# A change to a kernel

A Trainium2 kernel in raw Bass. Each change is traced through the code before it is run; then its result is given, and at the end why.

## The inputs

The reference program's inputs, by name, type and shape:

~~~text
L0_attn_x: float32 [4, 1024, 256]
L0_attn_Wq_down: float32 [256, 1024]
L0_attn_Wk_down: float32 [256, 1024]
L0_attn_Wv_down: float32 [256, 1024]
L0_attn_Wq_up_c: float32 [64, 8]
L0_attn_Wq_up_e: float32 [64, 8]
L0_attn_Wk_up_c: float32 [64, 8]
L0_attn_Wk_up_e: float32 [64, 8]
L0_attn_Wv_up: float32 [64, 16]
L0_attn_Wc: float32 [256, 256]
L0_ffn_gate_weight: float32 [8, 256]
L0_ffn_gate_up_proj: float32 [8, 512, 256]
L0_ffn_down_proj: float32 [8, 256, 256]
L0_ffn_similarity_matrix: float32 [8, 8]
~~~

## The kernel

This version passes the check below. Parts that the changes do not touch are left out, as marked.

~~~python
from contextlib import ExitStack
import numpy as np
import concourse.bass as bass
import concourse.mybir as mybir
F32 = mybir.dt.float32
F32R = mybir.dt.float32r
BF16 = mybir.dt.bfloat16
I32 = mybir.dt.int32
U32 = mybir.dt.uint32
ALU = mybir.AluOpType
ACT = mybir.ActivationFunctionType
AX = mybir.AxisListType
P = 128
# ... lines 14 to 16 left out
class Shapes:
    def __init__(self, x, gate_up, H=16):
        self.B, self.T, self.C = x.shape
        self.N = self.B * self.T
        self.NT = self.N // P
        self.E, f2, _ = gate_up.shape
# ... lines 23 to 28 left out
        self.H = H
        self.DH = self.C // H
# ... lines 31 to 33 left out
        self.engine, self.sem, self.n = engine, sem, 0
# ... lines 35 to 38 left out
class Route:
    def __init__(self, nc, sh, name, ctx, sem, FROM, weight, slot_u, block_expert, begin, started, oh_lo, consts):
        NT, E, NB = sh.NT, sh.E, sh.NB
        sb = lambda n, s, d=F32: ctx.enter_context(nc.sbuf_tensor(f"{name}_{n}", s, d))
        ps = lambda n, s: ctx.enter_context(nc.psum_tensor(f"{name}_{n}", s, F32))
        self.sh, self.FROM, self.weight, self.slot_u, self.block_expert = sh, FROM, weight, slot_u, block_expert
        self.consts, self.NQ, self.CH = consts, len(FROM) - 1, 2 * NT // 8
        self.G = G = max(b - a for a, b in zip(FROM, FROM[1:]))
# ... lines 47 to 50 left out
        self.count, self.carry = sb("count", [P, NT, E], BF16), sb("carry", [P, self.NQ + 1, G, E], BF16)
        self.eq, self.cand, self.rest = (sb(n, [P, G, E]) for n in ("eq", "cand", "rest"))
        self.least, self.top = sb("least", [P, G]), [sb(f"top{k}", [P, NT]) for k in range(2)]
        self.some, self.firsts = sb("some", [P, E]), sb("firsts", [P, E])
        self.mine = sb("mine", [P, G, 2, E])
# ... lines 56 to 71 left out
        assert G * E <= self.TOT and self.ONE + NT // 2 * E <= 512
# ... lines 73 to 87 left out
    def ranks(self, pe, q):
        E, NQ, count, carry, H = self.sh.E, self.NQ, self.count, self.carry, self.sh.NT // 2
        ones_b, upper_b = self.consts["ones_b"], self.consts["upper_b"]
# ... lines 91 to 99 left out
        if q == NQ - 1:
            pe.matmul(self.psR[q][:, self.TOT:self.TOT + E], ones_b[:, :], carry[:, NQ, 0, :], start=True, stop=True)
            for i in range(2):
                m = pe.matmul(self.psR[q][:, self.ONE:self.ONE + H * E], ones_b[:, :], self.oh[:, H * i:H * i + H, 0, :],
# ... lines 104 to 117 left out
    def partitions(self, act, i):
        act.wait_ge(self.hi_made, i + 1)
        tp = self.oh_tp[i % 3]
        act.activation(tp[:, :, 1, :], tp[:, :, 0, :], ACT.Copy, scale=self.consts["p_idx"][:, 0:1]).then_inc(self.p_made, 1)
    def prepare(self, dve, T):
        E, iota_e = self.sh.E, self.consts["iota_e"]
# ... lines 124 to 126 left out
    def choose(self, dve, T, q, k, source):
# ... lines 128 to 130 left out
        T(dve.tensor_reduce(self.top[k][:, at], source, AX.X, ALU.max))
        T(dve.tensor_tensor(self.eq[:, 0:n, :], source, over_e(self.top[k][:, at]), ALU.is_equal))
        T(dve.scalar_tensor_tensor(self.cand[:, 0:n, :], self.eq[:, 0:n, :], -float(E), over_t(self.consts["iota_e8"][:, :]),
                                   ALU.mult, ALU.add))
        T(dve.tensor_reduce(self.least[:, 0:n], self.cand[:, 0:n, :], AX.X, ALU.min))
        T(dve.tensor_tensor(self.oh[:, at, k, :], over_t(self.consts["iota_e"][:, :]), over_e(self.least[:, 0:n]), ALU.is_equal))
    def choices(self, dve, T, q, lg):
# ... lines 138 to 143 left out
        T(dve.tensor_reduce(self.some[:, :], c.rearrange("p t e -> p e t"), AX.X, ALU.add))
        T(dve.tensor_tensor(self.carry[:, q + 1, :, :], self.carry[:, q, :, :],
                            self.some[:, :].unsqueeze(1).to_broadcast([P, self.G, E]), ALU.add))
        dve.engine_nop().then_inc(self.counted, 1)
    def place(self, dve, T, q):
# ... lines 149 to 152 left out
        T(dve.tensor_reduce(self.rank[:, at, :], self.mine[:, 0:n, :, :], AX.X, ALU.add))
# ... lines 154 to 158 left out
    def low_places(self, dve, q):
        sh = self.sh
        for t in range(self.FROM[q], self.FROM[q + 1]):
            for k in range(2):
                m = dve.tensor_scalar(self.low(2 * t + k), self.consts["iota_fb"][:, :], self.lo[:, t, k:k + 1],
                                      float(sh.Y0 // P + t + sh.NT * k), ALU.is_equal, ALU.mult)
        m.then_inc(self.lo_made, 1)
    def block_places(self, dve, i):
        NB = self.sh.NB
# ... lines 168 to 170 left out
        dve.tensor_tensor(self.oh_tp[i % 3][:, :, 0, :], self.consts["iota_b"][:, :].unsqueeze(1).to_broadcast([P, 8, NB]),
# ... lines 172 to 175 left out
    def begins(self, dve, T):
# ... lines 177 to 183 left out
        T(dve.tensor_reduce(self.starts[:, :], self.eqs[:, :, :], AX.X, ALU.add))
    def shift(self, dve, T):
        NT, E = self.sh.NT, self.sh.E
        T(dve.tensor_tensor(self.begin.rearrange("p t k e -> p (t k) e"), self.oh[:, :, :, :].rearrange("p t k e -> p (t k) e"),
                            self.starts[:, :].unsqueeze(1).to_broadcast([P, 2 * NT, E]), ALU.mult))
        T(dve.tensor_reduce(self.begun[:, :, :], self.begin, AX.X, ALU.add))
        T(dve.tensor_tensor(self.hi[:, :, :], self.hi[:, :, :], self.begun[:, :, :], ALU.add))
    def similar(self, dve, T):
        E, H = self.sh.E, self.sh.NT // 2
# ... lines 193 to 195 left out
        T(dve.tensor_reduce(self.firsts[:, :], self.psR[self.NQ - 1][:, self.ONE:self.ONE + H * E].rearrange("p (t e) -> p e t", e=E),
                            AX.X, ALU.add))
# ... lines 198 to 201 left out
        T(dve.tensor_reduce(self.best[:, :], self.simm[:, :, :], AX.X, ALU.max))
        T(dve.tensor_tensor(self.eqs[:, :, :], self.simm[:, :, :], by_e(self.best[:, :]), ALU.is_equal))
        T(dve.scalar_tensor_tensor(self.moved[:, :, :], self.eqs[:, :, :], -float(E), by_j(self.consts["iota_e8"][:, :]),
                                   ALU.mult, ALU.add))
    def slots(self, dve, T):
# ... lines 207 to 211 left out
        T(dve.scalar_tensor_tensor(e[:, :], a, 0.0, self.consts["slot_id"][:, :], ALU.is_equal, ALU.mult))
# ... lines 213 to 218 left out
    def experts(self, dve, T):
        E, NB, iota_e, goal, use = self.sh.E, self.sh.NB, self.consts["iota_e"], self.goal, self.use
        T(dve.tensor_reduce(self.best_j[:, :], self.moved[:, :, :], AX.X, ALU.min))
# ... lines 222 to 226 left out
        T(dve.tensor_tensor(goal[:, :], goal[:, :], iota_e[:, :], ALU.add))
        dve.tensor_copy(self.step[:, 0:1], goal[:, 0:1])
        T(dve.tensor_tensor(self.step[:, 1:], goal[:, 1:], goal[:, 0:E - 1], ALU.subtract))
        T(dve.tensor_tensor(self.started, self.consts["iota_b"][:, :].unsqueeze(2).to_broadcast([P, NB, E]),
                            self.starts[:, :].unsqueeze(1).to_broadcast([P, NB, E]), ALU.is_ge))
        T(dve.tensor_tensor(self.started, self.started, self.step[:, :].unsqueeze(1).to_broadcast([P, NB, E]), ALU.mult))
        T(dve.tensor_reduce(self.be_f[:, :], self.started, AX.X, ALU.add))
        T(dve.tensor_copy(self.block_expert[:, :], self.be_f[:, :]))
    def weights(self, dve, T):
        w = self.weight
        dve.wait_ge(self.odds_done, 1)
        T(dve.tensor_scalar(self.weigh[:, :], self.odds[:, :], 1.0, None, ALU.add))
        T(dve.reciprocal(self.weigh[:, :], self.weigh[:, :]))
# ... lines 240 to 246 stand in the diff
    LAST = 2 * sh.B - 1
    BY_POOL = NG - 1
    with ExitStack() as ctx:
        sb = lambda n, s, d=F32: ctx.enter_context(nc.sbuf_tensor(f"{name}_{n}", s, d))
        room = [0]
        def part(width):
            room[0] += width
            return lent.whole[:, room[0] - width:room[0]]
        raw, wide = part(T), part(T)
        at = room[0]
        part(4 * CC * HALF)
        y_hi, y_lo = ([lent.place(f"{name}_{n}{j}", [CC, HALF], at + (2 * i + j) * CC * HALF, F32R) for j in range(2)]
                      for i, n in enumerate(("y_hi", "y_lo")))
        own = Area(nc, ctx, f"{name}_own", NT * P // 2)
        oh_lo = [own.place(f"{name}_oh_lo0", [NT * P], 0, BF16), lent.place(f"{name}_oh_lo1", [NT * P], at, BF16)]
# ... lines 262 to 267 left out
        psW = ctx.enter_context(nc.psum_tensor(f"{name}_psW", [P, W, 512], F32))
        psQ = ctx.enter_context(nc.psum_tensor(f"{name}_psQ", [P, 512], F32))
        route = Route(nc, sh, name, ctx, sem, (0, NT // 2, NT), weight, slot_u, block_expert, raw[:, 0:2 * NT * E], wide[:, 0:NB * E],
                      [a[:, :] for a in oh_lo], consts)
# ... lines 272 to 278 left out
        cols = lambda g: slice((g % 2) * HALF, (g % 2 + 1) * HALF)
        rows = lambda g: Y[g // 4][:, g // 2 % 2, :, cols(g)]
        first = H * (LAST // 2) + H // 2 * (LAST % 2)
        heads_of = slice(first, first + H // 2)
        GU, DN = 2 * sh.F * CC * E, C * CC * E
        with nc.Block(f"{name}_gate") as block:
            @block.sync
            def _(sp):
                def gate_up(i):
                    k, at = i // 8, slice(i % 8 * GU // 8, (i % 8 + 1) * GU // 8)
                    sp.dma_start(wgu[k][:, at].bitcast(F32), wg_d[k, :, at]).then_inc(gu_in, 16)
                def down(k, i):
                    at = slice(i * DN // 4, (i + 1) * DN // 4)
                    sp.dma_start(wdn[k][:, at].bitcast(F32), wd_d[k, :, at]).then_inc(dn_in, 16)
# ... lines 293 to 308 stand in the diff
                for i in range(4):
                    down(0, i)
                for h in range(4):
                    store(h)
                sp.wait_ge(yhi_done, NG)
                sp.wait_ge(dlo_done, NG - BY_POOL)
                for i in range(4):
                    down(1, i)
                for h in range(4, NG):
                    store(h)
                for j in range(RX):
                    sp.wait_ge(xn_out[j], 16 * len(range(j, NG, RX)))
                sp.wait_ge(wg_in, 16 * 4)
                sp.wait_ge(gu_in, 16 * 12)
# ... lines 323 to 343 left out
            def _(act):
# ... lines 345 to 350 left out
                def deviate(i):
                    at = slice(NT // 2 * i, NT // 2 * (i + 1))
                    act.wait_ge(squared, NT // 2 * (i + 1))
                    act.activation(std[:, at], squares[:, at], ACT.Sqrt, bias=consts["eps"][:, 0:1], scale=1.0 / C
                                   ).then_inc(std_done, 1)
                def square(g):
                    act.wait_ge(x_done, 2 * g + 2)
                    act.wait_ge(lg_done, 2 * g + 2)
                    for t in range(W * g, W * g + W):
                        if t >= 2:
                            act.wait_ge(squared, t - 1)
                        act.activation(psQ[:, t % 2 * C:t % 2 * C + C], X[:, t, :], ACT.Square, bias=lg[:, t, E:E + 1],
                                       accum_out=squares[:, t:t + 1]).then_inc(squared, 1)
                def normal(h):
# ... lines 365 to 367 left out
                    for a in range(W):
                        t = W * h + a
                        act.activation(XN[h % RX][:, a, :], X[:, t, :], ACT.Identity, bias=shift[:, t:t + 1],
# ... lines 371 to 394 left out
            def _(pool):
# ... lines 396 to 400 left out
                def scaled(q, z):
                    at = slice(q * HALF + z * HALF // 2, q * HALF + (z + 1) * HALF // 2)
                    y = Y[LAST // 4][:, LAST // 2 % 2, LAST % 2, q * HALF:(q + 1) * HALF]
# ... lines 404 to 418 left out
                for b, rows_b in enumerate(xg):
                    pool.indirect_dma_start(rows_b[:, :], None, xn_d[:, :],
                                            bass.IndirectOffsetOnAxis(ap=slot_u[:, b, 0:1], axis=0)).then_inc(gathered[b], 16)
            @block.vector
            def _(dve):
# ... lines 424 to 428 left out
                def add(g):
                    for u in range(2):
# ... lines 431 to 433 left out
                        dve.tensor_tensor(X[:, at, :], psW[:, 2 * u:2 * u + 2, 0:C], X[:, at, :], ALU.add).then_inc(x_done, 1)
# ... lines 435 to 472 left out
def first_gate(nc, sh, name, sem, X, weight, middle, x_d, xt_d, gate_d, sim_d, gu_d, dn_d, xn_d, wgu, wdn, slot_u, block_expert,
               spare, consts, xg, gathered):
    NT, E, C, F, CC, NB = sh.NT, sh.E, sh.C, sh.F, sh.CC, sh.NB
# ... lines 476 to 479 left out
    with ExitStack() as ctx:
        sb = lambda n, s, d=F32: ctx.enter_context(nc.sbuf_tensor(f"{name}_{n}", s, d))
        ps = lambda n, s: ctx.enter_context(nc.psum_tensor(f"{name}_{n}", s, F32))
        room = [0]
        def part(width):
            room[0] += width
            return spare[:, room[0] - width:room[0]]
# ... lines 487 to 498 left out
        route = Route(nc, sh, name, ctx, sem, (0, NT // 2, NT), weight, slot_u, block_expert,
                      lg_flat[:, 0:2 * NT * E], lg_flat[:, 0:NB * E], [xt_flat.bitcast(BF16)[:, i * NT * P:(i + 1) * NT * P] for i in range(2)], consts)
# ... lines 501 to 511 left out
        def parts(e):
            half = ng // 2
            for i in range(2):
                at = slice(e * ng + i * half, e * ng + (i + 1) * half)
                yield [w[:, at] for w in wgu]
# ... lines 517 to 523 left out
        with nc.Block(f"{name}_gate") as block:
            @block.sync
            def _(sp):
                def weights(e):
                    sp.dma_start(wgu[1][:, e * ng:(e + 1) * ng].bitcast(F32).rearrange("p (c f) -> p c f", c=CC),
# ... lines 529 to 531 left out
                def load(h):
                    at = slice(W * h, W * h + W)
                    sp.dma_start(X[:, at, :], x_t[:, at, :]).then_inc(x_in[h], 16)
# ... lines 535 to 538 left out
                def store(h):
                    src, made, landed, _, n = row(h)
                    sp.wait_ge(made, n)
# ... lines 542 to 566 left out
            def _(pe):
                def score(h):
# ... lines 569 to 571 left out
                    for c in range(CC):
                        m = pe.matmul(psL[h % 2][0:E, :], middle[:, c, 0:E], xT[h % RT][:, c, :], start=c == 0, stop=c == CC - 1)
                    m.then_inc(scored, 1)
                def back(h):
                    q = route.batch_of(W * h)
                    pe.wait_ge(lgt_done, h + 1)
                    for t in range(W):
                        at = (W * h + t - route.FROM[q]) * E
                        m = pe.transpose(logits[q][:, at:at + E], lgT[h % 2][:, t * P:(t + 1) * P],
                                         consts["ident"][0:E, 0:E])
                    m.then_inc(lg_done, 1)
                pe.wait_ge(gate_in, 16)
                for c in range(CC):
                    m = pe.matmul(psM[:, 0:E], consts["ones"][:, :], gate_w[:, c, :], start=c == 0, stop=c == CC - 1)
# ... lines 586 to 597 left out
            def _(act):
                def deviate(i):
                    at = slice(NT // 2 * i, NT // 2 * (i + 1))
                    act.wait_ge(var_done, NT // 2 * (i + 1))
                    act.activation(std[:, at], mv[:, at, 1], ACT.Sqrt, bias=consts["eps"][:, 0:1]).then_inc(std_done, 1)
                def normal(h):
                    dst, made, landed, before, _ = row(h)
# ... lines 605 to 607 left out
                    for a in range(W):
                        t = W * h + a
                        act.activation(dst[:, a, :], X[:, t, :], ACT.Identity, bias=shift[:, t:t + 1],
                                       scale=rstd[:, t:t + 1]).then_inc(made, 1)
# ... lines 612 to 645 left out
            def _(pool):
# ... lines 647 to 656 left out
                for b, rows in enumerate(xg):
                    pool.indirect_dma_start(rows[:, :], None, xn_d[:, :],
                                            bass.IndirectOffsetOnAxis(ap=slot_u[:, b, 0:1], axis=0)).then_inc(gathered[b], 16)
            @block.vector
            def _(dve):
                T = Seq(dve, route.dvs).then
                def measure(h):
                    dve.wait_ge(x_in[h], 16)
                    for t in range(W * h, W * h + W):
                        dve.bn_stats(stats[:, t, :], X[:, t, :]).then_inc(stat_done, 1)
# ... lines 667 to 677 left out
                def normal(h):
                    dst, made, landed, before, _ = row(h)
                    if before:
                        dve.wait_ge(landed, 16 * before)
                    for a in range(W):
                        t = W * h + a
                        dve.tensor_scalar(dst[:, a, :], X[:, t, :], rstd[:, t:t + 1], shift[:, t:t + 1], ALU.mult, ALU.add
                                          ).then_inc(made, 1)
# ... lines 686 to 689 left out
                dve.memset(middle[:, :, E:sh.M], -1.0 / C)
                dve.wait_ge(summed, 1)
                dve.wait_ge(gate_in, 16)
                dve.scalar_tensor_tensor(middle[:, :, 0:E], psM[:, 0:E].unsqueeze(1).to_broadcast([P, CC, E]), -1.0 / C,
# ... lines 694 to 719 left out
def moe(nc, sh, name, gate, X, weight, out_d, xn_d, ys_d, wgu, wdn, consts, out_done, early, w_d):
    NT, E, C, F, CC, NB = sh.NT, sh.E, sh.C, sh.F, sh.CC, sh.NB
    ctx = ExitStack()
    with ctx:
        sb = lambda n, s, d=F32: ctx.enter_context(nc.sbuf_tensor(f"{name}_{n}", s, d))
        held = []
        def sem(n):
            held.append(nc.alloc_semaphore(f"{name}_{n}"))
            return held[-1]
        slot_u = sb("slot_u", [P, NB, 2], U32)
        block_expert = sb("block_expert", [P, NB], I32)
        R = 4
        xg = [sb(f"xg{j}", [P, C]) for j in range(R)]
# ... lines 733 to 735 left out
        gathered, stored = ([sem(f"{n}{j}") for j in range(R)] for n in ("gathered", "stored"))
        saved = sem("saved") if early is not None else None
        gate(sem, slot_u, block_expert, xg, gathered)
        with ExitStack() as c1:
            sb1 = lambda n, s, d=F32: c1.enter_context(nc.sbuf_tensor(f"{name}_{n}", s, d))
            ps1 = lambda n, s, d=F32: c1.enter_context(nc.psum_tensor(f"{name}_{n}", s, d))
            sem1 = lambda n: c1.enter_context(nc.semaphore(f"{name}_{n}"))
# ... lines 743 to 750 left out
            with nc.Block(f"{name}_experts") as block:
                if early is not None:
                    @block.sync
                    def _(sp):
                        early.load(sp, h_done)
                        n = 0
                        for src, dst, width in ((wgu, w_d[0], CC * 2 * F), (wdn, w_d[1], 2 * CC * C)):
# ... lines 758 to 765 left out
                def _(pool):
                    def gather(b):
                        pool.wait_ge(x_turned, b - R + 1)
                        pool.indirect_dma_start(xg[b % R][:, :], None, xn_d[:, :],
                                                bass.IndirectOffsetOnAxis(ap=slot_u[:, b, 0:1], axis=0)
                                                ).then_inc(gathered[b % R], 16)
                    def scatter(b):
                        pool.wait_ge(y_copied, b + 1)
                        pool.indirect_dma_start(ys_d[:, :], bass.IndirectOffsetOnAxis(ap=slot_u[:, b, 1:2], axis=0),
# ... lines 775 to 783 left out
                def _(pe):
# ... lines 785 to 793 left out
                    def turn_x(b):
                        pe.wait_ge(gathered[b % R], 16 * (b // R + 1))
                        for c in range(CC):
                            m = pe.transpose(psX[b % 2][:, c, :], xg[b % R][:, c * P:(c + 1) * P], consts["ident"][:, :])
                        m.then_inc(x_turned, 1)
                    def gate_and_up(b):
                        if b not in expert:
                            expert[b] = pe.value_load(block_expert[0:1, b:b + 1], min_val=0, max_val=E - 1)
# ... lines 802 to 804 left out
                        three(psG[b % 2][:, :], x_hi[b % 2], x_lo[b % 2], wgu, expert[b] * (CC * 2 * F), 2 * F
                              ).then_inc(gu_done, 1)
                    def turn_h(b):
                        pe.wait_ge(h_done, b + 1)
                        for c in range(CC):
                            m = pe.transpose(psH[b % 2][:, c, :], h[b % 2][:, c * P:(c + 1) * P], consts["ident"][:, :])
# ... lines 811 to 819 left out
                    for b in range(NB + 2):
# ... lines 821 to 824 left out
                        if b + 1 < NB:
                            expert[b + 1] = pe.value_load(block_expert[0:1, b + 1:b + 2], min_val=0, max_val=E - 1)
# ... lines 827 to 852 left out
                def _(dve):
# ... lines 854 to 857 left out
                    if early is not None:
                        early.clear(dve)
# ... lines 860 to 872 left out
        if out_d is None:
            return held
        with ExitStack() as c1:
            sb1 = lambda n, s, d=F32: c1.enter_context(nc.sbuf_tensor(f"{name}_{n}", s, d))
            sem1 = lambda n: c1.enter_context(nc.semaphore(f"{name}_{n}"))
            R, W = 3, 4
# ... lines 879 to 884 left out
            y_t = ys_d[sh.Y0:sh.Y0 + 2 * sh.N, :].rearrange("(k t p) c -> k p t c", k=2, p=P)
            block = c1.enter_context(nc.Block(f"{name}_combine"))
            @block.vector
            def _(dve):
                for t in range(NT):
                    g, j, a = t // W, t // W % R, t % W
                    row = X[:, t, :]
                    if a == 0:
                        dve.wait_ge(got[j], 32 * (g // R + 1))
                    dve.scalar_tensor_tensor(half[t % 2][:, :], yg[0][j][:, a, :], weight[:, 0, t:t + 1], row,
                                             ALU.mult, ALU.add).then_inc(half_done, 1)
                    dve.wait_ge(half_done, t + 1)
                    dve.scalar_tensor_tensor(row, yg[1][j][:, a, :], weight[:, 1, t:t + 1], half[t % 2][:, :],
                                             ALU.mult, ALU.add).then_inc(o_done, 1)
            @block.sync
            def _(sp):
# ... lines 901 to 907 left out
                for g in range(NG):
                    sp.wait_ge(o_done, W * g + W)
                    sp.dma_start(out_t[:, W * g:W * g + W, :], X[:, W * g:W * g + W, :]).then_inc(out_done, 16)
                    if g + R < NG:
                        fetch(g + R)
                sp.wait_ge(out_done, 16 * NG)
HALF = 512
# ... lines 915 to 917 left out
class AttentionWeights:
    def __init__(self, nc, sh, ctx):
        sb = lambda n, s, d=F32: ctx.enter_context(nc.sbuf_tensor(f"a_{n}", s, d))
# ... lines 921 to 933 left out
class Area:
    def __init__(self, nc, ctx, name, words):
        self.nc, self.words = nc, words
        self.whole = ctx.enter_context(nc.sbuf_tensor(name, [P, words], F32))
# ... lines 938 to 940 left out
class Early:
    def __init__(self, nc, sh, ctx, spare, w_d, up_d, wc_d, rope_d):
        self.sh, self.w_d, self.up_d, self.wc_d, self.rope_d = sh, w_d, up_d, wc_d, rope_d
        size = sh.H // 2 * sh.C
        self.down = [spare[:, w * size:(w + 1) * size].rearrange("p (r c) -> p r c", c=sh.C) for w in range(3)]
        at = 3 * size
        self.up = spare[:, at:at + 6 * sh.DH].rearrange("p (w d) -> p w d", w=3)
        at += 6 * sh.DH
        self.wc, self.wct = (spare[:, a:a + sh.CC * sh.C].rearrange("p (c n) -> p c n", c=sh.CC) for a in (at, at + sh.CC * sh.C))
        at += 2 * sh.CC * sh.C
        self.rope = spare[:, at:at + 2 * sh.T].rearrange("p (a t) -> p a t", a=2)
        sem = lambda n: ctx.enter_context(nc.semaphore(f"early_{n}"))
# ... lines 953 to 956 left out
    def load(self, sp, passed):
        DH = self.sh.DH
        for n, w in enumerate((1, 0, 2)):
            sp.wait_ge(passed, 4 * n + 4)
            sp.dma_start(self.down[w][:, :, :], self.w_d[w].rearrange("(r p) c -> p r c", p=P)).then_inc(self.down_in[w], 16)
        sp.wait_ge(passed, 16)
        sp.dma_start(self.rope[:, :, :], self.rope_d.rearrange("a p t -> p a t")).then_inc(self.rope_in, 16)
        for tile, src in zip((self.wc, self.wct), self.wc_d):
            sp.dma_start(tile[:, :, :], src.rearrange("(c p) n -> p c n", p=P)).then_inc(self.wc_in, 16)
        sp.wait_ge(self.up_clear, 1)
        for w in (1, 0, 2):
            for h in range(2):
                at = h * DH
                for piece in self.up_d[w]:
# ... lines 971 to 977 stand in the diff
        VP = [area.place(f"a_VP{b}", [sh.T // P, sh.H, sh.DH + 1], area.WGU1 + b * size)
              for b in range(sh.B - 1)] + [own]
# ... lines 980 to 986 stand in the diff
    ident, w_c, lx = consts["ident"], made.w_c, made.lx
    assert PER == 4 and CC == 2
    with ExitStack() as ctx:
        sb = lambda n, s, d=F32: ctx.enter_context(nc.sbuf_tensor(f"p_{n}", s, d))
        sem = lambda n: ctx.enter_context(nc.semaphore(f"p_{n}"))
        two = lambda n, s, d=F32: [sb(f"{n}{j}", s, d) for j in range(2)]
        ALL = ("ke", "qe", "kc", "qc")
        rope, wc, wct, up, down = early.rope, early.wc, early.wct, early.up, early.down
        w_eff = [sb(f"w_eff{k}", [P, CC, 4 * C + E], F32R) for k in range(2)]
        size = PER * C
        assert CC * HALF == size and 4 * HALF == 2 * size
        place = lambda n, i, s, d=F32: area.place(f"p_{n}", s, i * size if i < 8 else area.WDN + (i - 8) * size, d)
        yg = [[place(f"yg{k}{j}", 8 + NF * k + j, [PER, C]) for j in range(NF)] for k in range(2)]
        XN, part0 = ([place(f"{n}{j}", i + j, [PER, C]) for j in range(2)] for n, i in (("XN", 14), ("part", 0)))
        x_hi, x_lo = ([place(f"{n}{j}", i + j, [CC, HALF], F32R) for j in range(2)] for n, i in (("x_hi", 2), ("x_lo", 4)))
        last = place("last", 6, [4, HALF], F32R)
# ... lines 1003 to 1005 left out
        kept = [spare[:, i * HALF:(i + 1) * HALF].bitcast(F32R) for i in range(12)] + [last[:, i, :] for i in range(4)]
        hi, lo = ({k: [kept[4 * i + 2 * s + j] for j in range(2)] for i, k in enumerate(ALL)} for s in range(2))
        es, t1 = ({k: sb(f"{n}_{k}", [P, HALF]) for k in ("ke", "qe")} for n in ("es", "t1"))
        used = len(VP[:-1]) * sh.T // P * H * (DH + 1)
        t2 = {k: area.place(f"p_t2_{k}", [HALF], area.WGU1 + used + i * HALF) for i, k in enumerate(("ke", "qe"))}
        psT = [ctx.enter_context(nc.psum_tensor(f"p_psT{c}", [P, HALF], F32)) for c in range(CC)]
        psP = [ctx.enter_context(nc.psum_tensor(f"p_psP{j}", [P, HALF], F32)) for j in range(4)]
        psV = [ctx.enter_context(nc.psum_tensor(f"p_psV{u}", [P, HALF], F32)) for u in range(2)]
        fold_ps = [[psP[0], psP[1]], [psP[2], psP[3]], [psV[0], psV[1]]]
        up_in, wc_in, rope_in, down_in = early.up_in, early.wc_in, early.rope_in, early.down_in
# ... lines 1016 to 1024 left out
        y_t = ys_d[sh.Y0:sh.Y0 + 2 * sh.N, :].rearrange("(k t p) c -> k p t c", k=2, p=P)
        FOLDS = [(w, c) for w in (1, 0, 2) for c in range(CC)]
        def fold(n):
# ... lines 1028 to 1032 left out
            return (src.rearrange("p (g k d) -> p k g d", g=H, k=2), made.scale if w == 0 else 1.0,
                    [k[:, c, base:base + 2 * P].rearrange("p (k g d) -> p k g d", k=2, g=H) for k in w_eff])
        nc.clear_and_free_semaphores(held)
        with nc.Block("project") as block:
            @block.sync
            def _(sp):
# ... lines 1039 to 1043 left out
                def store(k, g):
                    j, b, at = g % 2, g // 2, (g % 2) * HALF
                    D = KD if k[0] == "k" else QD
                    for part, tile in enumerate((hi, lo)):
                        row = part * DH + (DH // 2 if k[1] == "e" else 0)
                        sp.dma_start(D[b * H:(b + 1) * H, row:row + DH // 2, at:at + HALF],
# ... lines 1050 to 1070 left out
            def _(pe):
# ... lines 1072 to 1094 left out
                for c in range(CC):
                    for n in range(CC):
                        m = pe.matmul(psT[0][:, c * M:(c + 1) * M], wct[:, n, c * P:(c + 1) * P], middle[:, n, :],
# ... lines 1098 to 1122 left out
            def _(act):
                def first(g):
# ... lines 1125 to 1127 left out
                    for a in range(PER):
                        t = PER * g + a
                        act.activation(part0[g % 2][:, a, :], yg[0][g % NF][:, a, :], ACT.Copy, scale=weight[:, 0, t:t + 1]
                                       ).then_inc(part_done, 1)
                def deviate(g):
                    act.wait_ge(var_done, PER * (g + 1))
                    act.activation(std[:, g, :], mv[g % 2][:, :, 1], ACT.Sqrt, bias=consts["eps"][:, 0:1]
                                   ).then_inc(std_done, 1)
                def normal(g):
# ... lines 1137 to 1139 left out
                    for a in range(PER):
                        act.activation(XN[g % 2][:, a, :], X[:, PER * g + a, :], ACT.Identity, bias=shift[g % 2][:, a:a + 1],
# ... lines 1142 to 1159 left out
                def value_out(g, a):
                    n = PER * g + a
                    act.wait_ge(v_made, n + 1)
                    act.activation(VP[g // 2][:, PER * (g % 2) + a, :, 0:DH], psV[n % 2][:, 0:C].rearrange("p (h d) -> p h d", h=H),
                                   ACT.Copy).then_inc(v_out, 1)
                    act.activation(lx[:, n, 0:E], psV[n % 2][:, C:C + E], ACT.Copy, scale=std[:, g, a:a + 1]).then_inc(v_out, 1)
                for k in range(CC):
                    act.activation(w_eff[0][:, k, 4 * C:4 * C + E], middle[:, k, 0:E], ACT.Copy).then_inc(ghi_done, 1)
# ... lines 1168 to 1189 left out
                act.wait_ge(ones, len(VP))
# ... lines 1191 to 1208 left out
            def _(dve):
                def combine(g):
                    j = g % 2
                    dve.wait_ge(xs_done, g + 1)
                    for a in range(PER):
                        t = PER * g + a
                        dve.scalar_tensor_tensor(X[:, t, :], yg[1][g % NF][:, a, :], weight[:, 1, t:t + 1], X[:, t, :],
                                                 ALU.mult, ALU.add).then_inc(x_done, 1)
                    for a in range(PER):
                        dve.wait_ge(x_done, PER * g + a + 1)
                        dve.bn_stats(stats[j][:, a, :], X[:, PER * g + a, :]).then_inc(counted, 1)
# ... lines 1220 to 1238 left out
                def turn_e(k, g):
                    n = ("ke", "qe").index(k)
                    at = (g % 2) * HALF
                    if g >= 1:
                        dve.wait_ge(summed, 2 * (g - 1) + n + 1)
                    for i, tile in enumerate((t1, t2)):
                        q = NP * g + PACKS.index(k) + i
                        dve.wait_ge(packed, q + 1)
                        dve.tensor_tensor(tile[k][:, :], psP[q % 4][:, :], rope[:, i, at:at + HALF], ALU.mult
# ... lines 1248 to 1261 left out
                dve.tensor_tensor(w_eff[1][:, :, 4 * C:4 * C + E], middle[:, :, 0:E], w_eff[0][:, :, 4 * C:4 * C + E].bitcast(F32),
# ... lines 1263 to 1291 left out
            def _(pool):
                def add(g):
                    pool.wait_ge(part_done, PER * (g + 1))
                    rows = X[:, PER * g:PER * g + PER, :]
# ... lines 1296 to 1308 left out
                pool.memset(made.low[:, :, :], 0.0).then_inc(mask_made, 1)
                pool.memset(made.high[:, :, :], 0.0).then_inc(mask_made, 1)
                for v in VP:
                    pool.memset(v[:, :, :, DH:DH + 1].rearrange("p t h o -> p t (h o)"), 1.0).then_inc(ones, 1)
                pool.wait_ge(mask_made, 2)
                pool.wait_ge(ones, len(VP))
                Q = P // 2
                for g in range(2):
                    rows = slice(Q * g, Q * g + Q)
                    low, high = (lambda s, m=m: m[rows, s, :] for m in (made.low, made.high))
# ... lines 1319 to 1323 left out
                for g in range(2):
                    rows = slice(Q * g, Q * g + Q)
                    top = made.low[rows, 1, 0:Q]
# ... lines 1327 to 1345 left out
class Order:
    LEAD = 14
# ... lines 1348 to 1354 left out
    PER = 9
    def __init__(self, sh):
        self.G = sh.B * sh.H // 2
        self.n = self.PER * self.G
        assert sh.T == 2 * HALF and HALF == 4 * P
        assert sum(n for f in self.FILLS for _, _, n in f) == self.PER * HALF
        assert sum(self.span(*q)[1] for s in self.STEPS for q in s) == self.PER * HALF
        self.at_s, self.at_row, n = [], {}, 0
        for k in range(self.n):
            self.at_s.append(n)
            n += 2
            if k % self.PER == self.ACROSS and k // self.PER + 1 < self.G:
                self.at_row[k // self.PER + 1] = n
                n += 1
    def span(self, qh, kt):
        first = max(kt * P - qh * HALF, 0)
        return first, HALF - first
    def place(self, i, part):
# ... lines 1373 to 1379 stand in the diff
    G, L, PER, at_s, at_row = order.G, order.LEAD, order.PER, order.at_s, order.at_row
    Q, K3, NM, NS, NP, NK, LAG = P // 2, 3 * DH, 2, 3, 5, 4, 3
    ident, mask_low, mask_high = consts["ident"], made.low, made.high
    with ExitStack() as ctx:
        sb = lambda n, s, d=F32: ctx.enter_context(nc.sbuf_tensor(f"h_{n}", s, d))
        sem = lambda n: ctx.enter_context(nc.semaphore(f"h_{n}"))
        QT = [sb(f"QT{r}", [P, T], F32R) for r in range(NK)]
        KT = [area.place(f"h_KT{r}", [T], area.WGU1 - (NK - r) * T, F32R) for r in range(NK)]
        prob = [spare[:, r * 2 * HALF:(r + 1) * 2 * HALF].rearrange("p (h n) -> p h n", h=2) for r in range(NP)]
# ... lines 1389 to 1395 stand in the diff
        psS = [ctx.enter_context(nc.psum_tensor(f"h_psS{j}", [P, HALF], F32)) for j in range(NS)]
        psO = ctx.enter_context(nc.psum_tensor("h_psO", [P, 2, HALF // 2], F32))
        cleared, m_filled, m_read, least_done, s_filled, s_read, masked, pv_done, o_read, row_done, row_turned = (
            sem(n) for n in ("cleared", "m_filled", "m_read", "least_done", "s_filled", "s_read", "masked",
# ... lines 1400 to 1406 stand in the diff
        of = lambda b: slice(PR * b, PR * (b + 1))
        weights_d, GU = wg_d[0], wg_d.shape[2]
        def masks(k):
            per = sum(1 for i in range(PER) if order.diagonal(i))
            return per * (k // PER) + sum(1 for i in range(k % PER + 1) if order.diagonal(i))
        with nc.Block("heads") as block:
            @block.sync
            def _(sp):
                def load(p):
                    r = p % NK
                    if p >= NK:
                        sp.wait_ge(s_filled, at_s[PER * (p - NK) + PER - 1] + 2)
                    for h in range(2):
                        k, q = (tile[r][64 * h:64 * h + K3, :].bitcast(F32) for tile in (KT, QT))
                        sp.dma_start(k[0:DH, :], KD[2 * p + h, 0:DH, :]).then_inc(loaded[r], 16)
                        sp.dma_start(k[DH:K3, :], KD[2 * p + h, :, :]).then_inc(loaded[r], 16)
                        sp.dma_start(q[0:2 * DH, :], QD[2 * p + h, :, :]).then_inc(loaded[r], 16)
                        sp.dma_start(q[2 * DH:K3, :], QD[2 * p + h, 0:DH, :]).then_inc(loaded[r], 16)
# ... lines 1425 to 1432 left out
                def store(p):
                    sp.wait_ge(o_read, p + 1)
                    for h in range(2):
                        for z in range(2):
                            j = 2 * h + z
                            sp.dma_start(OD[2 * p + h, :, :].rearrange("d (q z c) -> d q z c", q=2, z=2)[:, :, z, :],
                                         OT[p % 2][32 * j:32 * j + 32, :, :]).then_inc(o_out[p % 2], 16)
                def denominators(b):
                    for r in range(2):
                        sp.wait_ge(o_out[r], 64 * (PH // 2) * (b + 1))
                    sp.dma_start(den[:, :], OD[of(b), DH, :].rearrange("h (s t) -> h s t", t=P)).then_inc(den_in, 16)
                def results(b):
                    if b >= 1:
                        sp.wait_ge(y_done, 4 * b)
                    sp.dma_start(raw[:, :], OD[of(b), 0:DH, :]).then_inc(y_in, 16)
                def keep(b):
                    sp.wait_ge(rec_done, b + 1)
                    sp.dma_start(RD[of(b), :].rearrange("h (s t) -> h s t", t=P), rec[:, :]).then_inc(rec_out, 16)
                def spread(b):
                    sp.wait_ge(rec_out, 16 * (b + 1))
                    sp.dma_start(wide[:, :], RD[of(b), :].unsqueeze(1).to_broadcast([PR, DH, T])).then_inc(y_in, 16)
                def fetch(i):
                    at = slice(i * GU // 8, (i + 1) * GU // 8)
                    sp.dma_start(wgu[0][:, at].bitcast(F32), weights_d[:, at]).then_inc(wg_in, 16)
# ... lines 1457 to 1460 left out
                for p in range(G):
                    b, m = p // PH - 1, p % PH
                    if p == 0:
                        sp.wait_ge(ones[NK - 1], 2)
                    if p + NK - 1 < G:
                        load(p + NK - 1)
                    if p >= 1:
                        store(p - 1)
                    if p + 1 < G:
                        move(p + 1)
                    if b >= 0 and m == 0:
                        denominators(b)
                    if b >= 0 and m == 1:
                        results(b)
                        keep(b)
                    if b >= 0 and m == 2:
                        spread(b)
# ... lines 1478 to 1485 stand in the diff
                    rows = slice(Q * h, Q * h + Q)
                    for s in range(2):
                        m = pe.matmul(out[:, h, at + Q * s:at + Q * s + Q], mask_low[rows, s, :], mask_high[rows, s, :],
                                      start=False, stop=s == 1)
                    return m
                def most(k):
                    p, i = k // PER, k % PER
                    r, out = p % NK, psM[k % NM]
                    if i == 0:
                        pe.wait_ge(loaded[r], 128 * (p // NK + 1))
                    if k >= NM:
                        pe.wait_ge(m_read, k - NM + 1)
                    at = 0
                    for qt, first, n in order.FILLS[i]:
# ... lines 1500 to 1509 left out
                def score(k):
# ... lines 1511 to 1514 left out
                    for n, (qh, kt) in enumerate(order.STEPS[i]):
                        first, width = order.span(qh, kt)
                        at = order.place(i, n)
                        for h in range(2):
# ... lines 1519 to 1522 left out
                            m = pe.matmul(psS[x % NS][:, at:at + width], KT[r][rows, kt * P:(kt + 1) * P],
                                          QT[r][rows, qh * HALF + first:(qh + 1) * HALF], start=True, stop=True)
# ... lines 1525 to 1530 left out
                def values(k):
# ... lines 1532 to 1538 left out
                    for step, n in order.VALUES[i]:
# ... lines 1540 to 1542 left out
                        for h in range(2):
                            for z in range(2):
                                j = 2 * h + z
                                src = prob[(k - i + step) % NP][:, h, at:at + width]
                                m = pe.matmul(psO[32 * j:32 * j + DH + 1, qh, first // 2:HALF // 2],
                                              VP[p // PR][:, kt, 2 * (p % PR) + h, :],
# ... lines 1549 to 1559 left out
                for k in range(order.n):
# ... lines 1561 to 1563 left out
                    if k % PER == order.ACROSS and k // PER + 1 < G:
# ... lines 1565 to 1572 left out
            def _(act):
# ... lines 1574 to 1577 left out
                def out(p):
                    act.wait_ge(pv_done, p + 1)
                    if p >= 2:
                        act.wait_ge(o_out[p % 2], 64 * (p // 2))
                    act.activation(OT[p % 2][:, :, :], psO[:, :, :], ACT.Copy).then_inc(o_read, 1)
                act.wait_ge(row_turned, 1)
                row_of(psS[NS - 1], 0).then_inc(row_done, 1)
                for k in range(order.n):
# ... lines 1586 to 1590 left out
                    if i == order.ACROSS and p + 1 < G:
# ... lines 1592 to 1596 left out
                out(G - 1)
# ... lines 1598 to 1603 left out
            def _(dve):
# ... lines 1605 to 1608 left out
                for k in range(order.n):
# ... lines 1610 to 1613 left out
                    for qt, first, n in order.FILLS[i]:
                        out = least[r][:, :, qt] if qt < 4 else part[r][:, first // HALF, :, qt - 4]
                        m = dve.tensor_reduce(out, psM[k % NM][:, :, at:at + n], AX.X, ALU.max, negate=True)
# ... lines 1617 to 1625 left out
            def _(pool):
# ... lines 1627 to 1630 left out
                def scaled(b, q, z):
                    if q == 0 and z == 0:
                        pool.wait_ge(y_in, 32 * (b + 1))
                    at = slice(q * HALF + z * HALF // 2, q * HALF + (z + 1) * HALF // 2)
                    y = Y[b // 4][:, b // 2 % 2, b % 2, q * HALF:(q + 1) * HALF].rearrange("p (t z c) -> p t z c", z=2, c=Q)[:, :, z, :]
# ... lines 1636 to 1649 left out
def make_constants(nc, sh, ctx):
    NT, E, NB = sh.NT, sh.E, sh.NB
    sb = lambda n, s, d=F32: ctx.enter_context(nc.sbuf_tensor(n, s, d))
# ... lines 1653 to 1659 left out
    with nc.semaphore("made") as made, nc.Block("constants") as block:
        @block.gpsimd
        def _(pool):
            pool.memset(c["ident"][:, :], 0.0).then_inc(made, 1)
            pool.memset(c["ones"][:, :], 1.0).then_inc(made, 1)
# ... lines 1665 to 1670 left out
            pool.iota(c["p_idx"][:, :], [[0, 1]], 0, 1, **small)
            pool.wait_ge(made, 2)
            pool.affine_select(c["ident"][:, :], c["ident"][:, :], [[-1, P]], ALU.not_equal, 1.0, 0, 1)
            pool.memset(c["ones_b"][:, :], 1.0).then_inc(made, 1)
            pool.iota(c["iota_fb"][:, :], [[1, P]], 0, 0, **small)
            pool.wait_ge(made, 3)
            pool.affine_select(c["upper_b"][:, :], c["ones_b"][:, :], [[1, P]], ALU.is_gt, 0.0, 0, -1)
    return c
def program(nc, sh, x, x_turned, wq_down, wk_down, wv_down, ups, wc, gate, gate_up, down, sim, rope, out):
    GU, DN = sh.E * sh.CC * 2 * sh.F, sh.E * sh.CC * sh.C
    dram = lambda n, s: nc.dram_tensor(n, s, F32).ap()
    xn, ys = dram("xn", [sh.N, sh.C]), dram("ys", [sh.Y0 + 2 * sh.N, sh.C])
    wg_d, wd_d = dram("wg_d", [2, P, GU]), dram("wd_d", [2, P, DN])
    OD, RD = dram("a_OD", [sh.B * sh.H, 32, sh.T]), dram("a_RD", [sh.B * sh.H, sh.T])
# ... lines 1685 to 1691 stand in the diff
        X = sb("X", [P, sh.NT, sh.C])
        weight, middle = sb("weight", [P, 2, sh.NT]), sb("middle", [P, sh.CC, sh.M])
        area = Area(nc, ctx, "area", 2 * GU + 2 * DN)
        area.WGU1, area.WDN = GU, 2 * GU
        wgu = [area.place(f"wgu{k}", [GU], k * GU, F32R) for k in range(2)]
        wdn = [area.place(f"wdn{k}", [DN], area.WDN + k * DN, F32R) for k in range(2)]
        assert sh.B == 4 and 2 * sh.CC * sh.T == DN
        Y = [area.place(f"Y{k}", [2, sh.CC, sh.T], area.WDN + k * DN) for k in range(2)]
        def first(sem, slot_u, block_expert, xg, gathered):
            first_gate(nc, sh, "m1", sem, X, weight, middle, x, x_turned, gate, sim, gate_up, down, xn, wgu, wdn, slot_u,
                       block_expert, spare, consts, xg, gathered)
        held = moe(nc, sh, "m1", first, X, weight, None, xn, ys, wgu, wdn, consts, out_done, early, (wg_d, wd_d))
# ... lines 1704 to 1711 stand in the diff
    freqs = np.arange(T, dtype=np.float32)[:, None] * inv[None, :]
    emb = np.concatenate((freqs, freqs), axis=-1)
    sign = np.where(np.arange(D) % 2 == 0, np.float32(-1), np.float32(1))
    tables = np.stack((np.cos(emb), np.sin(emb) * sign)).astype(np.float32)
    return np.tile(tables.transpose(0, 2, 1), (1, H, 1))
def kernel(**inputs):
    import concourse.bacc as bacc
    from concourse.bass_utils import run_bass_kernel_spmd
    a = {k[3:]: np.asarray(v) for k, v in inputs.items()}
    x = a["attn_x"]
    sh = Shapes(x, a["ffn_gate_up_proj"])
    given = {
        "x": x.reshape(sh.N, sh.C), "x_turned": x.reshape(sh.N, sh.C).T,
        "wq_down": a["attn_Wq_down"].T, "wk_down": a["attn_Wk_down"].T, "wv_down": a["attn_Wv_down"].T,
# ... lines 1726 to 1728 left out
        "gate": a["ffn_gate_weight"].T, "gate_up": a["ffn_gate_up_proj"].transpose(0, 2, 1),
        "down": a["ffn_down_proj"].transpose(0, 2, 1), "sim": a["ffn_similarity_matrix"],
        "rope": rope_tables(sh.T, sh.DH // 2, sh.H),
# ... lines 1732 to 1737 left out
    program(nc, sh, d["x"], d["x_turned"], d["wq_down"], d["wk_down"], d["wv_down"], ups, (d["wc"], d["wc_turned"]), d["gate"], d["gate_up"],
            d["down"], d["sim"], d["rope"], out)
    r = run_bass_kernel_spmd(nc, [given], core_ids=[0])
    return r.results[0]["out"].reshape(sh.B, sh.T, sh.C)
~~~

## The check

Each version is built for the chip and then run in the instruction-level simulator with its race detector on. The run must end, and the outputs must be finite and agree with the reference within bounds. A version can fail by a data race, a semaphore race, a deadlock, NaN or inf, wrong values, a read of memory that it has not written, or a refusal by the build. The simulator fills memory that was never written with NaN and refuses most reads of bytes that still belong to an earlier tile. The race detector takes semaphore waits and drains, with what follows from them, as order. Queue order serves between TensorE's matmuls and transposes, except in the row-tile case below; on another engine it does not order a compute instruction's write after an earlier compute instruction's read, whatever the distance. It also counts as data races, when nothing orders them, two engines on one PSUM bank and 32-partition quadrant, reads included; two matmuls from different row tiles of one tiling mode into one bank and quadrant; and two Pool instructions in which different Q7 cores both read or both write the same 16 partitions, the cores being counted from each operand's start partition. A wait on an engine's compute instruction covers its earlier compute instructions. Most reads of SBUF or PSUM bytes last written under another tensor's name are refused, padding included.

## Change 1, to the kernel above

~~~diff
--- before.py
+++ after.py
@@ -240,7 +240,7 @@
         T(dve.tensor_scalar(w[:, 0, :], self.weigh[:, :], 0.5, None, ALU.mult))
         T(dve.tensor_tensor(w[:, 1, :], w[:, 0, :], self.odds[:, :], ALU.mult))
 def second_gate(nc, sh, name, sem, X, lx, Y, weight, OD, RD, w_c, sim_d, wg_d, wd_d, xn_d, wgu, wdn, slot_u, block_expert,
-                lent, consts, xg, gathered, wg_in):
+                lent, consts, xg, gathered, wg_in, o_out):
     NT, E, C, CC, NB, T, H, DH = sh.NT, sh.E, sh.C, sh.CC, sh.NB, sh.T, sh.H, sh.DH
     W, RX, Q, M = 4, 3, P // 2, sh.M
     NG, CE = NT // W, C + M
@@ -293,16 +293,16 @@
                 def store(h):
                     sp.wait_ge(xn_done, W * (h + 1))
                     sp.dma_start(xn_t[:, W * h:W * h + W, :], XN[h % RX][:, :, :]).then_inc(xn_out[h % RX], 16)
+                for r in range(2):
+                    sp.wait_ge(o_out[r], 64 * (sh.B * H // 4))
                 sp.dma_start(den[0:Q, :], OD[heads_of, DH, :].rearrange("h (s t) -> h s t", t=P)).then_inc(den_in, 16)
                 sp.dma_start(raw[:, :], OD[heads_of, 0:DH, :]).then_inc(y_in, 16)
                 route.similarities(sp, sim_d)
-                gate_up(4)
-                gate_up(5)
                 sp.wait_ge(rec_done, 1)
                 sp.dma_start(RD[heads_of, :].rearrange("h (s t) -> h s t", t=P), rec[0:Q, :]).then_inc(rec_out, 16)
                 sp.wait_ge(rec_out, 16)
                 sp.dma_start(wide[:, :], RD[heads_of, :].unsqueeze(1).to_broadcast([H // 2, DH, T])).then_inc(y_in, 16)
-                for i in range(6, 16):
+                for i in range(4, 16):
                     gate_up(i)
                 sp.wait_ge(yhi_done, NG // 2)
                 sp.wait_ge(plo_done, CC * NG // 2)
@@ -971,7 +971,7 @@
                     width = piece.shape[1]
                     sp.dma_start(self.up[64 * h:64 * h + 64, w, at:at + width], piece).then_inc(self.up_in, 16)
                     at += width
-def attention(nc, sh, X, weight, middle, ys_d, OD, RD, made, Y, area, wgu, wg_d, wg_in, early, spare, consts, held):
+def attention(nc, sh, X, weight, middle, ys_d, OD, RD, made, Y, area, wgu, wg_d, wg_in, o_out, early, spare, consts, held):
     with ExitStack() as ctx:
         own = ctx.enter_context(nc.sbuf_tensor("a_VP", [P, sh.T // P, sh.H, sh.DH + 1], F32))
         size = sh.T // P * sh.H * (sh.DH + 1)
@@ -980,7 +980,7 @@
         dram = lambda n, s: nc.dram_tensor(n, s, F32).ap()
         QD, KD = (dram(f"a_{n}", [sh.B * sh.H, 2 * sh.DH, sh.T]) for n in ("QD", "KD"))
         project(nc, sh, X, weight, middle, ys_d, VP, QD, KD, made, area, early, spare, consts, held)
-        heads(nc, sh, VP, QD, KD, OD, RD, Y, made, area, wgu, wg_d, wg_in, spare, consts)
+        heads(nc, sh, VP, QD, KD, OD, RD, Y, made, area, wgu, wg_d, wg_in, o_out, spare, consts)
 def project(nc, sh, X, weight, middle, ys_d, VP, QD, KD, made, area, early, spare, consts, held):
     C, CC, H, DH, T, PR, E, M = sh.C, sh.CC, sh.H, sh.DH, sh.T, sh.H // 2, sh.E, sh.M
     NG, PER, NP, NF = sh.N // HALF, HALF // P, len(PACKS), 3
@@ -1373,7 +1373,7 @@
         return sum(self.span(*q)[1] for q in self.STEPS[i][:part])
     def diagonal(self, i):
         return [self.place(i, n) for n, (qh, kt) in enumerate(self.STEPS[i]) if kt * P >= qh * HALF]
-def heads(nc, sh, VP, QD, KD, OD, RD, Y, made, area, wgu, wg_d, wg_in, spare, consts):
+def heads(nc, sh, VP, QD, KD, OD, RD, Y, made, area, wgu, wg_d, wg_in, o_out, spare, consts):
     B, T, CC, H, DH = sh.B, sh.T, sh.CC, sh.H, sh.DH
     PR = H // 2
     order = Order(sh)
@@ -1389,7 +1389,7 @@
         part = [sb(f"part{r}", [P, 2, 2, 4]) for r in range(2)]
         least = [sb(f"least{r}", [P, 2, 8]) for r in range(2)]
         row = [sb(f"row{r}", [16, P], F32R) for r in range(2)]
-        OT = [sb(f"OT{r}", [P, 2, HALF // 2]) for r in range(2)]
+        OT = [spare[:, (16 + r) * HALF:(17 + r) * HALF].rearrange("p (q c) -> p q c", q=2) for r in range(2)]
         den, rec = sb("den", [Q, P]), sb("rec", [Q, P])
         raw, wide = (spare[:, at:at + T] for at in (NP * 2 * HALF, NP * 2 * HALF + T))
         psM = [ctx.enter_context(nc.psum_tensor(f"h_psM{j}", [P, 2, HALF], F32)) for j in range(NM)]
@@ -1400,7 +1400,6 @@
                              "pv_done", "o_read", "row_done", "row_turned"))
         loaded, ones = ([sem(f"{n}{r}") for r in range(NK)] for n in ("loaded", "ones"))
         moved = [sem(f"moved{r}") for r in range(2)]
-        o_out = [sem(f"o_out{r}") for r in range(2)]
         den_in, rec_done, rec_out, y_done = (sem(n) for n in ("den_in", "rec_done", "rec_out", "y_done"))
         y_in = sem("y_in")
         PH = PR // 2
@@ -1478,8 +1477,6 @@
                     if m == 3 and p < 4 * PH:
                         fetch(p // PH)
                 store(G - 1)
-                for r in range(2):
-                    sp.wait_ge(o_out[r], 64 * (G // 2))
             @block.tensor
             def _(pe):
                 def masked_scores(out, h, at):
@@ -1685,7 +1682,7 @@
     with ExitStack() as ctx:
         sb = lambda n, s, d=F32: ctx.enter_context(nc.sbuf_tensor(n, s, d))
         consts = make_constants(nc, sh, ctx)
-        out_done, wg_in = (ctx.enter_context(nc.semaphore(n)) for n in ("out_done", "wg_in"))
+        out_done, wg_in, *o_out = (ctx.enter_context(nc.semaphore(n)) for n in ("out_done", "wg_in", "o_out0", "o_out1"))
         lent = Area(nc, ctx, "spare", SPARE)
         spare = lent.whole
         early = Early(nc, sh, ctx, spare, (wq_down, wk_down, wv_down), ups, wc, rope)
@@ -1704,8 +1701,8 @@
         made = AttentionWeights(nc, sh, ctx)
         def second(sem, slot_u, block_expert, xg, gathered):
             second_gate(nc, sh, "m2", sem, X, made.lx, Y, weight, OD, RD, made.w_c, sim, wg_d, wd_d, xn, wgu, wdn, slot_u,
-                        block_expert, lent, consts, xg, gathered, wg_in)
-        attention(nc, sh, X, weight, middle, ys, OD, RD, made, Y, area, wgu, wg_d, wg_in, early, spare, consts, held)
+                        block_expert, lent, consts, xg, gathered, wg_in, o_out)
+        attention(nc, sh, X, weight, middle, ys, OD, RD, made, Y, area, wgu, wg_d, wg_in, o_out, early, spare, consts, held)
         moe(nc, sh, "m2", second, X, weight, out, xn, ys, wgu, wdn, consts, out_done, None, None)
 def rope_tables(T, D, H):
     inv = np.float32(1.0) / np.float32(10000.0) ** (np.arange(0, D, 2, dtype=np.float32) / np.float32(D))
~~~

### Trace

1. Hunks in order.
- `second_gate` takes `o_out`.
- Its sync stream gains two waits `sp.wait_ge(o_out[r], 64 * (sh.B * H // 4))` before the `den` and `raw` loads. `gate_up(4)` and `gate_up(5)` move into `range(4, 16)`.
- `attention` and `heads` pass `o_out`.
- `OT` becomes two slices of `spare` instead of own SBUF tensors.
- The local `o_out` semaphores and the final wait of the `heads` sync stream go.
- `program` allocates `o_out0` and `o_out1`, and both calls carry them.

2. Argument plumbing. `out_done, wg_in, *o_out = (...)` over four names binds `o_out` to a list of two. `second_gate(..., gathered, wg_in, o_out)` matches its new signature. `attention(..., wg_d, wg_in, o_out, early, ...)` and `heads(..., wg_d, wg_in, o_out, spare, consts)` match in position too. The semaphores live in the program's context, so they outlast both blocks.

3. Do the wait values agree with the increments? `sh.B == 4` is asserted and `H=16`, so `G = 4*16//2 = 32`. `store(p)` issues four DMAs, each `.then_inc(o_out[p % 2], 16)`, giving 64 per p. Sixteen values of p have each parity, so each semaphore ends at 1024. The new wait is 64 * (64 // 4) = 1024. The full count is required, so no partial DMA completion can satisfy it. The Trainium skill's DMA page says that only the full increment means the data landed, and this wait asks for exactly that.

4. Inner waits of `heads`. `denominators(b)` asks for 64 * 2 * (b + 1). At b=0 it runs at p=4, after `store(3)`, and needs 128 on each: p=0,2 and p=1,3. At b=6 it runs at p=28 and needs 896: fourteen stores of each parity, the last being p=26 and p=27. `out(p)` waits 64 * (p // 2): p=2 needs 64 and p=31 needs 960, the count after p=29. Could a later store fill an earlier count? `store(p)` waits `o_read` p+1, which follows `out(p)`, which itself waits for the previous store of that parity. The counts cannot mix.

5. Does the last OD read still follow its write? `LAST = 7`, `first = 16*3 + 8*1 = 56`, so `heads_of` is 56 to 63. Those rows are written by `store(28)` to `store(31)`. The added waits stand on the same sync stream before both `dma_start` reads of `OD`, so the reads are issued after the data landed. OD is closed.

6. Bytes of the new `OT`. HALF is 512: `OT[0]` is spare words 8192 to 8703, and `OT[1]` is 8704 to 9215. The view `p (q c) -> p q c` with q=2 gives c=256, which equals the old shape `[P, 2, HALF // 2]`. In `heads`, `prob` takes 5*1024 words, 0 to 5119. `raw` is 5120 to 6143 and `wide` 6144 to 7167. None meets 8192.

7. Is the slice inside `spare`? DN = 2*CC*T = 4096 = E*CC*C, and X rows hold C. With DH = C // 16 and CC = 2, C is 256 and DH is 16. `Early` takes `down` 3*2048 = 6144, `up` 96 to 6240, `wc` and `wct` 1024 to 7264, and `rope` 2048 to 9312. Spare therefore holds at least 9312 words, and 9216 fits. SBUF use falls by 4 KiB.

8. The slice lies on `rope`, 7264 to 9311. Who last reads it? `turn_e` in the `project` block reads `rope[:, i, at:at + HALF]` on VectorE. `heads` opens a separate `nc.Block("heads")` after `project` returns, and ScalarE writes `OT` only in `out(p)`, after `pv_done`. That product depends on K and Q loaded from `KD` and `QD`, which were built from the rope results. The old contents are dead. `rope` and `OT` are both views of the same `spare` tensor, so the name agrees, and each DMA reads what the ScalarE copy wrote on all 128 partitions.

9. Operand legality. `act.activation(OT[p % 2][:, :, :], psO[:, :, :], ACT.Copy)` writes fp32 to SBUF at a 4-byte offset; the DMA source `OT[p % 2][32*j:32*j + 32, :, :]` takes its partitions from dim 0. Both are legal.

10. The removed final wait. After `store(31)` is issued the `heads` sync stream may end with stores of p=30 and p=31 in flight. They read 8192 to 9215 while other engines enter the gate. Only the sync stream has the new wait. Can another engine write those words first? Printed uses in `second_gate` are `raw` 0 to 1023, `wide` 1024 to 2047, and the reservation `part(4 * CC * HALF)`, 4096 words, 2048 to 6143. `y_hi` and `y_lo` fill exactly that range, and `oh_lo1` starts at 2048 with 4096 bf16, 2048 words. All end at 6144.

11. Where do further `part` calls lead? Lines 262 to 267 are left out, and they might continue from 6144. Three XN tiles of 1024 words placed there would end at 9216 and meet `OT`. Nothing printed places XN there. This is an open point, and the printed lines do not show a conflict.

12. Other buffers once covered by that wait: `OT` was the only source of those stores. As own tensors its bytes would have been released at the exit of `heads`, whereas `spare` stays allocated in `program`. The new slice closes the reuse by fresh SBUF tensors.

13. Moved weight loads. `range(4, 16)` issues twelve, matching `sp.wait_ge(gu_in, 16 * 12)`. Slices 0 to 3 come from `fetch`, whose waits total 16*4. Slices 4 and 5 are issued later than before, behind `rec_done` and `rec_out`. Does `rec_done` need them? It comes from `den`, loaded first, so no cycle forms. The tail of `wgu[0]` under `KT` was last read by TensorE in the finished block.

14. Could the new sync wait hang? It needs only stores already issued in `heads`, whose `o_read` waits were passed. It ends.

15. Weighing: counts, shapes, names and OD order all agree. The riskiest access is the in-flight read of `OT` beyond the end of the `heads` block. The line that closes it for OD is `sp.wait_ge(o_out[r], 64 * (sh.B * H // 4))`. In SBUF the slice `spare[:, (16 + r) * HALF:(17 + r) * HALF]` lies above every printed placement of the gate. The remaining doubt is a data race through unseen placements in the spare area. The forecast is that the version passes.

Verdict before the run: it passes the check (chance of passing: 66 in 100).

### Result

The version passed the check. It also gave the right result on a Trainium2 chip.

## Why change 1 passed

A near version read memory that it had not written, or went out of bounds:

~~~text
RuntimeError: Attempt to read data for sbuf tensor h_OT1 (id: 157) accessed memory that's potentially conflicting with
  - m2_below (line 42, 
~~~

From that version to this one:

~~~diff
--- before.py
+++ after.py
@@ -1390,5 +1390,5 @@
         least = [sb(f"least{r}", [P, 2, 8]) for r in range(2)]
         row = [sb(f"row{r}", [16, P], F32R) for r in range(2)]
-        OT = [sb(f"OT{r}", [P, 2, HALF // 2]) for r in range(2)]
+        OT = [spare[:, (16 + r) * HALF:(17 + r) * HALF].rearrange("p (q c) -> p q c", q=2) for r in range(2)]
         den, rec = sb("den", [Q, P]), sb("rec", [Q, P])
         raw, wide = (spare[:, at:at + T] for at in (NP * 2 * HALF, NP * 2 * HALF + T))
~~~

The change drops the wait that ended the sync stream of `heads`. The stores of p=30 and p=31 may then still be reading `OT` when the block is left. What keeps fresh SBUF tensors of the gate off these bytes is `OT = [spare[:, (16 + r) * HALF:(17 + r) * HALF]...`. The bytes belong to `spare`, made in `program` and live to the end.

In the near version `OT` was `sb(f"OT{r}", ...)`, entered in the `ExitStack` of `heads` and released on exit. Its message names `h_OT1` as read while the bytes conflict with `m2_below`. The `m2` prefix and line 42, the `sb` lambda of `Route`, point to a tensor of the second gate's `Route`. The reading instruction is likely a late `sp.dma_start` of `store`; the message does not name it. The reuse of the bytes comes from the message.

In the passing kernel before the change, `sp.wait_ge(o_out[r], 64 * (G // 2))`, that is 1024, protected `OT` inside `heads`. The same count, `64 * (sh.B * H // 4)` = 1024, now stands before the `OD` loads and orders data in DRAM. A DMA page of the Trainium skill says that the full increment means the data has landed.

The printed gate uses of `spare` end at word 6144, below `OT` at 8192 to 9215. The pass covers the unseen ones in simulation, and the chip result was right.

The trace in hindsight. The forecast was right. Step 12 decided it: own tensors would be released at the exit of `heads`, while `spare` stays allocated. Steps 3 and 5 close the `OD` order.

Step 10 is false in "All end at 6144": `oh_lo1` starts at 2048 with 2048 words and ends at 4096. Only the `y_hi` and `y_lo` range ends at 6144, so the conclusion stands.

Steps 10 and 11 rest partly on left-out lines. The pass with the race detector on settles the doubt of step 11 for the simulator: no access in the gate meets the late reads of `OT` unordered.

To carry over. When a wait for outgoing DMAs moves past the end of a scope, check that their source buffer outlives that scope and that nothing rewrites its bytes before the moved wait, besides checking the order on the destination.
